# A change to a kernel

A Trainium2 kernel in Tile for eight cores. Each change is traced through the code before it is run; then its result is given, and at the end why.

## The inputs

From the reference program:

~~~python
kernel_name = 'mk_xattn_ffn_d1_seqx_r8_48dec6'
~~~

The reference program's inputs, by name, type and shape, before any split over the cores:

~~~text
x: bfloat16 [64, 64, 128]
ctx_1024: bfloat16 [64, 64, 128]
L0_xattn_Wq: bfloat16 [128, 128]
L0_xattn_bq: bfloat16 [128]
L0_xattn_Wk: bfloat16 [128, 128]
L0_xattn_bk: bfloat16 [128]
L0_xattn_Wv: bfloat16 [128, 128]
L0_xattn_bv: bfloat16 [128]
L0_xattn_Wo: bfloat16 [128, 128]
L0_xattn_bo: bfloat16 [128]
L0_ffn_gate_w: bfloat16 [8, 128]
L0_ffn_w1: bfloat16 [8, 128, 448]
L0_ffn_w2: bfloat16 [8, 448, 128]
L0_ffn_w3: bfloat16 [8, 128, 448]
~~~

## The kernel

This version passes the check below.

~~~python
import ml_dtypes
import numpy as np
import concourse.bass as bass
import concourse.tile as tile
from concourse import mybir
from concourse.libnrt import (
    PhysicalAddress,
    get_dma_mask_from_physical,
    logical_to_physical_core_id,
)
BF = mybir.dt.bfloat16
F32 = mybir.dt.float32
ALU = mybir.AluOpType
ACTF = mybir.ActivationFunctionType
AX = mybir.AxisListType
ENG = mybir.EngineType
NP = 4
EPS = 1e-5
CAP = 20
SCALE = float(1.0 / np.sqrt(8.0))
def input_shard_spec():
    eight = ("core_a", "core_b", "hbm")
    return {"x": (eight, None, None), "ctx_1024": (eight, None, None)}
def _constants():
    i = np.arange(128)
    ident = np.eye(128, dtype=np.float32)
    tri = ((i[:, None] // 64 == i[None, :] // 64) & (i[:, None] <= i[None, :])).astype(np.float32)
    qmask = ((i[:, None] // 8) % 8 == np.arange(8)[None, :]).astype(np.float32)
    slot = np.arange(40)
    mine = slot[None, :] // CAP == i[:, None] // 64
    code = np.where(mine, slot[None, :] % CAP + 1, -1).astype(np.float32)
    codes = np.repeat(code[:, :, None], 8, axis=2).reshape(128, 320)
    first = np.concatenate([ident, -ident, qmask], axis=1).astype(ml_dtypes.bfloat16)
    third = np.concatenate([tri, codes], axis=1).astype(ml_dtypes.bfloat16)
    return first, third
def kernel(tc, ins, outs):
    nc = tc.nc
    out = outs[0]
    V, S, G, T = nc.vector, nc.scalar, nc.gpsimd, nc.tensor
    first, third = _constants()
    c1_dram = nc.inline_tensor(first, name="consts_a")
    c3_dram = nc.inline_tensor(third, name="consts_b")
    with (
        tc.sbuf_pool(name="keep", bufs=1) as keep,
        tc.sbuf_pool(name="work", bufs=2) as work,
        tc.psum_pool(name="ps", bufs=1) as ps,
    ):
        turn = {}
        def bank(kind, shape, dt=F32):
            ids = {"sc": (0, 1), "st": (2, 3, 4), "m": (5, 6)}.get(kind, (kind,))
            n = turn.get(kind, 0)
            turn[kind] = n + 1
            k = ids[n % len(ids)]
            return ps.tile(shape, dt, tag=f"bank{k}", name=f"bank{k}")
        x_sb = keep.tile([128, NP, 128], BF, name="x_sb")
        c_sb = keep.tile([128, 2, 2, 128], BF, name="c_sb")
        c1 = keep.tile([128, 264], BF, name="c1")
        c3 = keep.tile([128, 128 + 320], BF, name="c3")
        w_sb = keep.tile([128, 4, 128], BF, name="w_sb")
        bias = keep.tile([128, 3], BF, name="bias")
        bo = keep.tile([1, 128], BF, name="bo")
        gw = keep.tile([8, 128], BF, name="gw")
        w1 = keep.tile([128, 8, 512], BF, name="w1")
        w3 = keep.tile([128, 8, 512], BF, name="w3")
        w2 = keep.tile([128, 8, 4, 128], BF, name="w2")
        def tok(ap):
            return ap.rearrange("b s d -> (b s) d").rearrange("(p t) d -> t p d", t=128)
        def pairs(ap):
            return ap.rearrange("b s d -> (b s) d").rearrange("(h m y) d -> m h y d", m=128, y=2)
        xv, cv = tok(ins["x"]), pairs(ins["ctx_1024"])
        nc.sync.dma_start(out=c1[:], in_=c1_dram[:, :])
        nc.scalar.dma_start(out=c_sb[:], in_=cv)
        nc.sync.dma_start(out=w_sb[:, 1, :], in_=ins["L0_xattn_Wk"][:, :])
        nc.scalar.dma_start(out=x_sb[:, 0:1], in_=xv[:, 0:1])
        nc.sync.dma_start(out=bias[:, 1:2], in_=ins["L0_xattn_bk"][:].unsqueeze(1))
        nc.sync.dma_start(out=w_sb[:, 0, :], in_=ins["L0_xattn_Wq"][:, :])
        nc.sync.dma_start(out=bias[:, 0:1], in_=ins["L0_xattn_bq"][:].unsqueeze(1))
        nc.sync.dma_start(out=x_sb[:, 1:2], in_=xv[:, 1:2])
        nc.sync.dma_start(out=w_sb[:, 2, :], in_=ins["L0_xattn_Wv"][:, :])
        nc.sync.dma_start(out=x_sb[:, 2:4], in_=xv[:, 2:4])
        nc.sync.dma_start(out=w_sb[:, 3, :], in_=ins["L0_xattn_Wo"][:, :])
        nc.sync.dma_start(out=c3[:], in_=c3_dram[:, :])
        nc.sync.dma_start(out=bias[:, 2:3], in_=ins["L0_xattn_bv"][:].unsqueeze(1))
        nc.sync.dma_start(out=bo[:], in_=ins["L0_xattn_bo"][:].unsqueeze(0))
        nc.sync.dma_start(out=gw[:], in_=ins["L0_ffn_gate_w"][:, :])
        for h in range(2):
            e = slice(4 * h, 4 * h + 4)
            nc.sync.dma_start(out=w1[:, e, 0:448], in_=ins["L0_ffn_w1"][e].rearrange("e d f -> d e f"))
            nc.sync.dma_start(out=w3[:, e, 0:448], in_=ins["L0_ffn_w3"][e].rearrange("e d f -> d e f"))
            for q in range(4):
                nc.sync.dma_start(
                    out=w2[:, 4 * h + q, 0:3],
                    in_=ins["L0_ffn_w2"][4 * h + q, 0:384].rearrange("(c p) d -> p c d", p=128),
                )
            nc.sync.dma_start(
                out=w2[0:64, e, 3], in_=ins["L0_ffn_w2"][e, 384:448].rearrange("e p d -> p e d")
            )
        S.preload_act_table_set("natural_log_exp_and_others")
        ident = c1[:, 0:128]
        nident = c1[:, 128:256]
        qmask = c1[:, 256:264]
        tri = c3[:, 0:128]
        codes = c3[:, 128:448].rearrange("p (c e) -> p c e", e=8)
        warm = keep.tile([128, 512], BF, name="warm")
        eps = keep.tile([128, 1], F32, name="eps")
        vbd = keep.tile([128, 8, 8, 2, 9], BF, name="vbd")
        ones = keep.tile([128, 128], BF, name="ones")
        comb = keep.tile([128, NP, 8, 64], BF, name="comb")
        gbuf = [keep.tile([128, 2, 2, 64], BF, name=f"gbuf{k}") for k in range(6)]
        kmask = keep.tile([128, 8, 64], BF, name="kmask")
        x1f = keep.tile([128, NP, 128], F32, name="x1f")
        ebase = keep.tile([128, 16], F32, name="ebase")
        mhalf = keep.tile([128, 1], F32, name="mhalf")
        wT = keep.tile([128, 4, 128], BF, name="wT")
        cT = keep.tile([128, NP, 128], BF, name="cT")
        kT = keep.tile([128, NP, 128], BF, name="kT")
        kx = keep.tile([128, 8, 8, 64], BF, name="kx")
        qT = keep.tile([128, NP, 128], BF, name="qT")
        xT = keep.tile([128, NP, 128], BF, name="xT")
        xn = keep.tile([128, NP, 128], BF, name="xn")
        cb = keep.tile([128, 128], BF, name="cb")
        gT = keep.tile([128, 8], BF, name="gT")
        wqT, wkT, wvT, woT = (wT[:, n, :] for n in range(4))
        st1 = keep.tile([128, NP, 6], F32, name="st1")
        mv1 = keep.tile([128, NP, 2], F32, name="mv1")
        rs1 = keep.tile([128, NP], F32, name="rs1")
        x1 = keep.tile([128, NP, 128], BF, name="x1")
        xn2 = keep.tile([128, NP, 128], BF, name="xn2")
        lg = keep.tile([128, NP, 8], F32, name="lg")
        top = keep.tile([128, NP, 8], F32, name="top")
        sel = keep.tile([128, NP, 8], BF, name="sel")
        posk = keep.tile([128, NP, 8], BF, name="posk")
        disp = keep.tile([128, NP, 40, 8], BF, name="disp")
        xd = keep.tile([128, 2, 8, 2, 40], BF, name="xd")
        dl = keep.tile([128, NP, 8], F32, name="dl")
        ex = keep.tile([128, NP, 8], F32, name="ex")
        sm = keep.tile([128, NP], F32, name="sm")
        rsm = keep.tile([128, NP], F32, name="rsm")
        pr = keep.tile([128, NP, 8], BF, name="pr")
        cbT = keep.tile([128, 2, 8, 128], BF, name="cbT")
        ob = keep.tile([128, NP, 128], BF, name="ob")
        gath = keep.tile([128, 2, 8, 2, 128], BF, name="gath")
        def fills():
            V.memset(warm[:], 0.0)
            V.memset(eps[:], EPS)
            V.memset(mhalf[:], -0.5)
            V.memset(ebase[:], float(np.e))
            V.memset(vbd[:], 0.0)
            for j2 in range(2):
                V.memset(vbd[64 * j2 : 64 * j2 + 64, :, :, j2, 8:9], 1.0)
        def late_fills():
            G.memset(ones[:], 1.0)
            G.memset(cb[:], 0.0)
            for g in gbuf:
                G.memset(g[:], 0.0)
            G.memset(w1[:, :, 448:512], 0.0)
            G.memset(w3[:, :, 448:512], 0.0)
            G.memset(w2[64:128, :, 3], 0.0)
            G.memset(comb[:], 0.0)
        def keep_warm(n, cols=512):
            pz = bank(7, [128, 512])
            for k in range(n):
                T.matmul(pz[:, 0:cols], warm[:, 0:128], warm[:, 0:cols])
        def load_w(n):
            pw = bank("m", [128, 128], BF)
            T.transpose(pw[:], w_sb[:, n, :], ident)
            S.copy(wT[:, n], pw[:])
        def load_ctx(h, copy):
            pc = bank("m", [128, 2, 128], BF)
            for y in range(2):
                T.transpose(pc[:, y, :], c_sb[:, h, y, :], ident)
            copy(
                cT[:, 2 * h : 2 * h + 2].rearrange("d p (b y i) -> d (p b) y i", b=2, y=2),
                pc[:].rearrange("d y (b i) -> d b y i", b=4),
            )
        def keys(p0, p1):
            n = p1 - p0
            pk = bank("st", [128, n, 128])
            T.matmul(pk[:].rearrange("d p t -> d (p t)"), wkT, cT[:, p0:p1].rearrange("d p t -> d (p t)"))
            S.activation(kT[:, p0:p1], pk[:], ACTF.Identity, bias=bias[:, 1:2])
        def mask_keys(eng, p):
            return eng.tensor_tensor(
                kx[:, 2 * p : 2 * p + 2],
                kT[:, p].rearrange("d (b k) -> d b k", b=2).unsqueeze(2).broadcast_to([128, 2, 8, 64]),
                kmask[:].unsqueeze(1).broadcast_to([128, 2, 8, 64]),
                ALU.mult,
            )
        def stats1(p0, p1):
            for p in range(p0, p1):
                V.bn_stats(st1[:, p], x_sb[:, p, :])
                V.bn_aggr(mv1[:, p], st1[:, p])
            S.activation(rs1[:, p0:p1], mv1[:, p0:p1, 1], ACTF.Ln, bias=eps[:])
            S.activation(rs1[:, p0:p1], rs1[:, p0:p1], ACTF.Exp, scale=-0.5)
        def norm1(p):
            V.tensor_scalar(
                xn[:, p, :], x_sb[:, p, :], mv1[:, p, 0:1], rs1[:, p : p + 1], ALU.subtract, ALU.mult
            )
        def queries(p0, p1, kind="st"):
            n = p1 - p0
            px = bank("m", [128, n, 128], BF)
            for p in range(p0, p1):
                T.transpose(px[:, p - p0, :], xn[:, p, :], ident)
            S.copy(xT[:, p0:p1], px[:])
            pq = bank(kind, [128, n, 128])
            T.matmul(pq[:].rearrange("d p t -> d (p t)"), wqT, xT[:, p0:p1].rearrange("d p t -> d (p t)"))
            S.activation(qT[:, p0:p1], pq[:], ACTF.Identity, bias=bias[:, 0:1])
        def values():
            pv = bank("st", [128, 8, 8, 8])
            for b in range(8):
                cols = cT[:].rearrange("d p t -> d (p t)")[:, 64 * b : 64 * b + 64]
                for j2 in range(2):
                    T.matmul(
                        pv[64 * j2 : 64 * j2 + 64, b],
                        cols,
                        wvT.rearrange("d (h j e) -> d h j e", j=2, e=8)[:, :, j2],
                    )
            return pv
        def place_values(pv, b0, b1):
            for j2 in range(2):
                r = slice(64 * j2, 64 * j2 + 64)
                S.copy(vbd[r, b0:b1, :, j2, 0:8], pv[r, b0:b1])
        def out_bias():
            pcb = bank("m", [1, 128])
            T.matmul(pcb[:], bias[:, 2:3], woT)
            V.tensor_tensor(cb[0:1, :], pcb[:], bo[:], ALU.add)
            pg = bank("m", [128, 8], BF)
            T.transpose(pg[:], gw[:], ident[0:8, 0:8])
            V.tensor_copy(gT[:], pg[:])
        A = [dict() for p in range(NP)]
        def scores(p):
            a = A[p]
            a["sc"] = [bank("sc", [128, 8, 64]) for r in range(2)]
            for b2 in range(2):
                for r in range(2):
                    rows = slice(64 * r, 64 * r + 64)
                    T.matmul(
                        a["sc"][r][64 * b2 : 64 * b2 + 64],
                        qT[rows, p, 64 * b2 : 64 * b2 + 64],
                        kx[rows, 2 * p + b2].rearrange("d j k -> d (j k)"),
                    )
            a["mx"] = [work.tile([128, 8], BF, name=f"mx{r}", tag=f"mx{r}") for r in range(2)]
            a["pT"] = [work.tile([128, 4, 2, 64], BF, name=f"pT{r}", tag=f"pT{r}") for r in range(2)]
        def maxes(p, r):
            V.tensor_reduce(A[p]["mx"][r][:], A[p]["sc"][r][:], AX.X, ALU.max)
        def scores_t(p, spin=0):
            a = A[p]
            a["st"] = [bank("st", [128, 4, 2, 64]) for r in range(2)]
            for k in range(spin):
                T.matmul(a["st"][0][:].rearrange("k j b q -> k (j b q)"), warm[:, 0:128], warm[:])
            for jp in range(4):
                for b2 in range(2):
                    for r in range(2):
                        rows = slice(64 * r, 64 * r + 64)
                        T.matmul(
                            a["st"][r][:, jp, b2],
                            kx[rows, 2 * p + b2, 2 * jp : 2 * jp + 2].rearrange("d j k -> d (j k)"),
                            qT[rows, p, 64 * b2 : 64 * b2 + 64],
                            start=jp == 0 and b2 == 0,
                            stop=False,
                        )
        def less_max(p, r):
            a = A[p]
            for jp in range(4):
                for j2 in range(2):
                    h = 2 * jp + j2
                    T.matmul(
                        a["st"][r][64 * j2 : 64 * j2 + 64, jp],
                        a["mx"][r][:, h : h + 1].broadcast_to([128, 64]),
                        nident,
                        start=False,
                        stop=jp == 3,
                    )
        def expo(p, r):
            S.activation(A[p]["pT"][r][:], A[p]["st"][r][:], ACTF.Exp, scale=SCALE)
        def av(p, r):
            a = A[p]
            if r == 0:
                a["po"] = bank(7, [128, 8, 2, 9])
            for jp in range(4):
                for b2 in range(2):
                    T.matmul(
                        a["po"][64 * b2 : 64 * b2 + 64, 4 * r + jp],
                        a["pT"][r][:, jp, b2],
                        vbd[:, 2 * p + b2, 4 * r + jp].rearrange("k j d -> k (j d)"),
                    )
        def norm(p):
            a = A[p]
            rec = work.tile([128, 8, 2], F32, name="rec", tag="rec")
            V.reciprocal(rec[:], a["po"][:, :, :, 8])
            a["on"] = work.tile([128, 8, 2, 8], BF, name="on", tag="on")
            V.tensor_tensor(
                a["on"][:],
                a["po"][:, :, :, 0:8],
                rec[:].unsqueeze(3).broadcast_to([128, 8, 2, 8]),
                ALU.mult,
            )
        def turn_o(p, copy):
            a = A[p]
            pot = bank("m", [128, 128], BF)
            T.transpose(pot[:], a["on"][:].rearrange("q h j d -> q (h j d)"), ident)
            a["oT"] = work.tile([128, 128], BF, name="oT", tag="oT")
            copy(a["oT"][:], pot[:])
        def project(p, copy):
            py = bank("m", [128, 128])
            T.matmul(py[:], ident, x_sb[:, p, :], start=True, stop=False)
            T.matmul(py[:], ones[:], cb[:], start=False, stop=False)
            T.matmul(py[:], A[p]["oT"][:], woT, start=False, stop=True)
            copy(x1f[:, p, :], py[:])
            G.tensor_copy(x1[:, p, :], x1f[:, p, :])
        def stats2(p):
            a = A[p]
            st2 = work.tile([128, 6], F32, name="ln_st", tag="ln_st")
            a["mv"] = work.tile([128, 2], F32, name="ln_mv", tag="ln_mv")
            V.bn_stats(st2[:], x1f[:, p, :])
            V.bn_aggr(a["mv"][:], st2[:])
        def rstd2(p):
            a = A[p]
            a["rs"] = work.tile([128, 1], F32, name="ln_rs", tag="ln_rs")
            S.activation(a["rs"][:], a["mv"][:, 1:2], ACTF.Ln, bias=eps[:])
            S.activation(a["rs"][:], a["rs"][:], ACTF.Exp, scale=-0.5)
        def rstd2_pool(p):
            a = A[p]
            a["rs"] = work.tile([128, 1], F32, name="ln_rs", tag="ln_rs")
            V.tensor_scalar(a["rs"][:], a["mv"][:, 1:2], EPS, None, ALU.add)
            G.tensor_tensor(a["rs"][:], a["rs"][:], mhalf[:], ALU.pow)
        def norm2(p):
            a = A[p]
            V.tensor_scalar(
                xn2[:, p, :], x1f[:, p, :], a["mv"][:, 0:1], a["rs"][:], ALU.subtract, ALU.mult
            )
        def turn_x(p, copy):
            a = A[p]
            pxt = bank("m", [128, 128], BF)
            T.transpose(pxt[:], xn2[:, p, :], ident)
            a["x2T"] = work.tile([128, 128], BF, name="x2T", tag="x2T")
            copy(a["x2T"][:], pxt[:])
        def logits(p):
            plg = bank("m", [128, 8])
            T.matmul(plg[:], A[p]["x2T"][:], gT[:])
            V.tensor_copy(lg[:, p], plg[:])
            V.max(top[:, p, :], lg[:, p, :])
        sh = [128, 2, 8]
        def select(h):
            hp = slice(2 * h, 2 * h + 2)
            V.tensor_tensor(sel[:, hp], lg[:, hp], top[:, hp, 1:2].broadcast_to(sh), ALU.is_ge)
            ppos = bank("m", [128, 2, 8])
            T.matmul(ppos[:], tri, sel[:, hp])
            V.tensor_tensor(dl[:, hp], lg[:, hp], top[:, hp, 0:1].broadcast_to(sh), ALU.subtract)
            V.tensor_tensor(posk[:, hp], ppos[:], sel[:, hp], ALU.mult)
        def exp_probs(h):
            hp = slice(2 * h, 2 * h + 2)
            S.activation(ex[:, hp], dl[:, hp], ACTF.Exp)
        def exp_probs_pool(h):
            hp = slice(2 * h, 2 * h + 2)
            G.tensor_tensor(
                ex[:, hp].rearrange("t p e -> t (p e)"), ebase[:],
                dl[:, hp].rearrange("t p e -> t (p e)"), ALU.pow,
            )
        def slots(p):
            V.tensor_tensor(
                disp[:, p],
                posk[:, p].unsqueeze(1).broadcast_to([128, 40, 8]),
                codes,
                ALU.is_equal,
            )
        def dispatch(p):
            pd = bank("m", [128, 40, 8])
            T.matmul(pd[:], xn2[:, p, :], disp[:, p])
            S.copy(xd[:, p // 2, :, p % 2, :], pd[:].rearrange("d c e -> d e c"))
        def probs(h):
            hp = slice(2 * h, 2 * h + 2)
            V.tensor_reduce(sm[:, hp], ex[:, hp], AX.X, ALU.add)
            V.reciprocal(rsm[:, hp], sm[:, hp])
            V.tensor_tensor(pr[:, hp], ex[:, hp], rsm[:, hp].unsqueeze(2).broadcast_to(sh), ALU.mult)
            for p in (2 * h, 2 * h + 1):
                G.tensor_tensor(
                    comb[:, p, :, 0:40],
                    disp[:, p].rearrange("t c e -> t e c"),
                    pr[:, p].unsqueeze(2).broadcast_to([128, 8, 40]),
                    ALU.mult,
                )
        def combine_weights(h, kind):
            pct = bank(kind, [128, 8, 128], BF)
            for p2 in range(2):
                for e in range(8):
                    T.transpose(pct[64 * p2 : 64 * p2 + 64, e, :], comb[:, 2 * h + p2, e, :], ident)
            V.tensor_copy(cbT[:, h], pct[:])
        X = [dict() for k in range(16)]
        PF = [None, None]
        def residual(h):
            PF[h] = [bank(p2, [128, 128]) for p2 in range(2)]
            for p2 in range(2):
                T.matmul(PF[h][p2][:], ident, x1[:, 2 * h + p2, :], start=True, stop=False)
        def hidden(k):
            h, e = divmod(k, 8)
            a = X[k]
            a["h1"] = bank(2 + 2 * (k % 2), [128, 4, 80])
            a["h3"] = bank(3 + 2 * (k % 2), [128, 4, 80])
            rhs = xd[:, h, e].rearrange("d p c -> d (p c)")
            for c in range(4):
                T.matmul(a["h1"][:, c, :], w1[:, e, 128 * c : 128 * c + 128], rhs)
            for c in range(4):
                T.matmul(a["h3"][:, c, :], w3[:, e, 128 * c : 128 * c + 128], rhs)
        def gate(k):
            a = X[k]
            a["g"] = []
            for u in range(2):
                sl = work.tile([128, 2, 80], BF, name=f"sl{u}", tag=f"sl{u}")
                S.activation(sl[:], a["h1"][:, 2 * u : 2 * u + 2], ACTF.Silu)
                g = gbuf[2 * (k % 3) + u]
                V.tensor_tensor(
                    g[:, :, :, 0:40],
                    a["h3"][:, 2 * u : 2 * u + 2].rearrange("f k (p c) -> f k p c", p=2),
                    sl[:].rearrange("f k (p c) -> f k p c", p=2),
                    ALU.mult,
                )
                a["g"].append(g)
        def down(k):
            a, e = X[k], k % 8
            pe = bank(6 + k % 2, [128, 128])
            for c in range(4):
                T.matmul(
                    pe[:], a["g"][c // 2][:, c % 2].rearrange("f p c -> f (p c)"), w2[:, e, c, :],
                    start=c == 0, stop=c == 3,
                )
            a["eo"] = eos[k % 8]
            S.copy(a["eo"][:], pe[:])
        def combine(ks):
            for k in ks:
                h, e = divmod(k, 8)
                for p2 in range(2):
                    r = slice(64 * p2, 64 * p2 + 64)
                    T.matmul(PF[h][p2][:], cbT[r, h, e, :], X[k]["eo"][r, :], start=False, stop=e == 7)
        eos = [keep.tile([128, 128], BF, name=f"eo{k}") for k in range(8)]
        def finish(h):
            S.copy(ob[:, 2 * h, :], PF[h][0][:])
            V.tensor_copy(ob[:, 2 * h + 1, :], PF[h][1][:])
        rows = out.rearrange("b s d -> (b s) d").rearrange("(r h p t) d -> t h r p d", r=8, h=2, t=128)
        def gather(cc, h):
            arr = cc.sems[h]
            hp = slice(2 * h, 2 * h + 2)
            for arm in tc.SwitchCoreId([ENG.Pool, ENG.SP], n=256):
                rank = arm.logical % 8
                if rank == 0:
                    nc.sync.dma_start(out=rows[:, h, 0], in_=ob[:, hp])
                    inc = 0
                    for r in range(1, 8):
                        src = logical_to_physical_core_id(
                            arm.logical % 128 + r, arm.node_id_4 & 1, trn_type="TRN2"
                        )
                        inc += get_dma_mask_from_physical(src, arm.pa.phys).bit_count()
                    if h == 0:
                        cc.wait_entry_barrier(synchronizes=[gath[:]])
                    cc.wait_inc(arr, inc, acquire=[gath[:, h]])
                    for p in range(2):
                        nc.sync.dma_start(out=rows[:, h, 1:8, p], in_=gath[:, h, 1:8, p])
                else:
                    root = logical_to_physical_core_id(
                        arm.logical % 128 - rank, arm.node_id_4 & 1, trn_type="TRN2"
                    )
                    to = PhysicalAddress.from_phys(root, node_id=arm.node_id_4)
                    cc.remote_dma(
                        gath[:, h, rank], ob[:, hp], remote_sem=arr, pid=to.pnc, routing_id=to.rid,
                        dma_engine_mask=get_dma_mask_from_physical(arm.pa.phys, root),
                    )
        fills()
        MAN = {ENG.PE, ENG.Activation, ENG.DVE, ENG.Pool}
        with tc.manual_schedule(engines=MAN):
            keep_warm(5)
            keep_warm(1, 256)
            V.tensor_copy(kmask[:], qmask.unsqueeze(2).broadcast_to([128, 8, 64]))
            load_ctx(0, V.tensor_copy)
            load_w(1)
            keep_warm(1)
            stats1(0, 1)
            keys(0, 1)
            load_w(0)
            load_ctx(1, S.copy)
            keep_warm(2, 256)
            norm1(0)
            keys(1, 2)
            queries(0, 1)
            mask_keys(V, 0)
            stats1(1, 2)
            keep_warm(1, 256)
            mask_keys(V, 1)
            norm1(1)
            keys(2, 4)
            load_w(2)
            scores(0)
            keep_warm(2)
            queries(1, 2)
            scores_t(0, 1)
            maxes(0, 0)
            mask_keys(G, 2)
            mask_keys(G, 3)
            late_fills()
            pv = values()
            less_max(0, 0)
            expo(0, 0)
            place_values(pv, 0, 2)
            maxes(0, 1)
            stats1(2, 4)
            keep_warm(2)
            for i in range(NP):
                if i + 1 < NP:
                    scores(i + 1)
                less_max(i, 1)
                if i == 0:
                    norm1(2)
                    norm1(3)
                if i > 0:
                    norm(i - 1)
                if i > 1:
                    stats2(i - 2)
                    rstd2(i - 2)
                expo(i, 1)
                av(i, 0)
                if i == 0:
                    place_values(pv, 2, 8)
                    load_w(3)
                    queries(2, 4, "m")
                if i > 0:
                    turn_o(i - 1, S.copy)
                if i > 2:
                    logits(i - 3)
                if i + 1 < NP:
                    scores_t(i + 1, 1)
                    maxes(i + 1, 0)
                if i == 0:
                    out_bias()
                if i > 1:
                    norm2(i - 2)
                if i > 0:
                    project(i - 1, S.copy)
                if i > 1:
                    turn_x(i - 2, S.copy)
                if i + 1 < NP:
                    less_max(i + 1, 0)
                    maxes(i + 1, 1)
                    expo(i + 1, 0)
                av(i, 1)
            logits(1)
            norm(3)
            select(0)
            turn_o(3, V.tensor_copy)
            stats2(2)
            rstd2(2)
            exp_probs(0)
            S.preload_act_table_set("silu_and_others")
            slots(0)
            slots(1)
            project(3, V.tensor_copy)
            dispatch(0)
            dispatch(1)
            stats2(3)
            rstd2_pool(3)
            norm2(2)
            turn_x(2, S.copy)
            probs(0)
            logits(2)
            hidden(0)
            norm2(3)
            turn_x(3, V.tensor_copy)
            logits(3)
            select(1)
        with tc.collective(replica_groups=[list(range(8))], shared_outs=[gath[:]], sems=2) as cc:
            with tc.manual_schedule(engines=MAN):
                hidden(1)
                gate(0)
                slots(2)
                slots(3)
                exp_probs_pool(1)
                for k in range(16):
                    if k + 1 < 16:
                        gate(k + 1)
                    down(k)
                    if k + 2 < 16:
                        hidden(k + 2)
                    if k == 0:
                        dispatch(2)
                        dispatch(3)
                    if k == 2:
                        combine_weights(0, 0)
                        residual(0)
                    if k == 5:
                        combine(range(0, 4))
                        probs(1)
                    if k == 8:
                        combine(range(4, 8))
                        finish(0)
                    if k == 9:
                        combine_weights(1, 0)
                        residual(1)
                    if k == 13:
                        combine(range(8, 12))
                combine(range(12, 16))
                finish(1)
            gather(cc, 0)
            gather(cc, 1)
~~~

## The check

Each version is built for the chip and then run in the instruction-level simulator with its race detector on. The run must end, and the outputs must be finite and agree with the reference within bounds. A version can fail by a data race, a semaphore race, a deadlock, NaN or inf, wrong values, a read of memory that it has not written, or a refusal by the build. The simulator fills memory that was never written with NaN and refuses most reads of bytes that still belong to an earlier tile. Tile gives a tile its slot at its first write; tiles of one tag take their slots in the order in which the code first writes them, while other ready work may be reordered; a deadlock over slots is found when the kernel is built.

## Change 1, to the kernel above

~~~diff
--- before.py
+++ after.py
@@ -68,21 +68,20 @@
         def pairs(ap):
             return ap.rearrange("b s d -> (b s) d").rearrange("(h m y) d -> m h y d", m=128, y=2)
         xv, cv = tok(ins["x"]), pairs(ins["ctx_1024"])
+        nc.sync.dma_start(out=x_sb[:, 0:1], in_=xv[:, 0:1])
+        nc.scalar.dma_start(out=c_sb[:], in_=cv)
         nc.sync.dma_start(out=c1[:], in_=c1_dram[:, :])
-        nc.scalar.dma_start(out=c_sb[:], in_=cv)
         nc.sync.dma_start(out=w_sb[:, 1, :], in_=ins["L0_xattn_Wk"][:, :])
-        nc.scalar.dma_start(out=x_sb[:, 0:1], in_=xv[:, 0:1])
+        nc.sync.dma_start(out=w_sb[:, 0, :], in_=ins["L0_xattn_Wq"][:, :])
+        nc.gpsimd.dma_start(out=x_sb[:, 1:4], in_=xv[:, 1:4])
+        nc.gpsimd.dma_start(out=w_sb[:, 2, :], in_=ins["L0_xattn_Wv"][:, :])
+        nc.gpsimd.dma_start(out=w_sb[:, 3, :], in_=ins["L0_xattn_Wo"][:, :])
         nc.sync.dma_start(out=bias[:, 1:2], in_=ins["L0_xattn_bk"][:].unsqueeze(1))
-        nc.sync.dma_start(out=w_sb[:, 0, :], in_=ins["L0_xattn_Wq"][:, :])
         nc.sync.dma_start(out=bias[:, 0:1], in_=ins["L0_xattn_bq"][:].unsqueeze(1))
-        nc.sync.dma_start(out=x_sb[:, 1:2], in_=xv[:, 1:2])
-        nc.sync.dma_start(out=w_sb[:, 2, :], in_=ins["L0_xattn_Wv"][:, :])
-        nc.sync.dma_start(out=x_sb[:, 2:4], in_=xv[:, 2:4])
-        nc.sync.dma_start(out=w_sb[:, 3, :], in_=ins["L0_xattn_Wo"][:, :])
-        nc.sync.dma_start(out=c3[:], in_=c3_dram[:, :])
         nc.sync.dma_start(out=bias[:, 2:3], in_=ins["L0_xattn_bv"][:].unsqueeze(1))
         nc.sync.dma_start(out=bo[:], in_=ins["L0_xattn_bo"][:].unsqueeze(0))
         nc.sync.dma_start(out=gw[:], in_=ins["L0_ffn_gate_w"][:, :])
+        nc.sync.dma_start(out=c3[:], in_=c3_dram[:, :])
         for h in range(2):
             e = slice(4 * h, 4 * h + 4)
             nc.sync.dma_start(out=w1[:, e, 0:448], in_=ins["L0_ffn_w1"][e].rearrange("e d f -> d e f"))
@@ -157,14 +156,14 @@
             G.memset(w3[:, :, 448:512], 0.0)
             G.memset(w2[64:128, :, 3], 0.0)
             G.memset(comb[:], 0.0)
-        def keep_warm(n, cols=512):
-            pz = bank(7, [128, 512])
+        def keep_warm(n, cols=512, kind=7):
+            pz = bank(kind, [128, 512])
             for k in range(n):
                 T.matmul(pz[:, 0:cols], warm[:, 0:128], warm[:, 0:cols])
-        def load_w(n):
+        def load_w(n, copy):
             pw = bank("m", [128, 128], BF)
             T.transpose(pw[:], w_sb[:, n, :], ident)
-            S.copy(wT[:, n], pw[:])
+            copy(wT[:, n], pw[:])
         def load_ctx(h, copy):
             pc = bank("m", [128, 2, 128], BF)
             for y in range(2):
@@ -196,11 +195,16 @@
                 xn[:, p, :], x_sb[:, p, :], mv1[:, p, 0:1], rs1[:, p : p + 1], ALU.subtract, ALU.mult
             )
         def queries(p0, p1, kind="st"):
+            turn_q(p0, p1)
+            make_q(p0, p1, kind)
+        def turn_q(p0, p1):
             n = p1 - p0
             px = bank("m", [128, n, 128], BF)
             for p in range(p0, p1):
                 T.transpose(px[:, p - p0, :], xn[:, p, :], ident)
             S.copy(xT[:, p0:p1], px[:])
+        def make_q(p0, p1, kind="st"):
+            n = p1 - p0
             pq = bank(kind, [128, n, 128])
             T.matmul(pq[:].rearrange("d p t -> d (p t)"), wqT, xT[:, p0:p1].rearrange("d p t -> d (p t)"))
             S.activation(qT[:, p0:p1], pq[:], ACTF.Identity, bias=bias[:, 0:1])
@@ -215,10 +219,10 @@
                         wvT.rearrange("d (h j e) -> d h j e", j=2, e=8)[:, :, j2],
                     )
             return pv
-        def place_values(pv, b0, b1):
+        def place_values(pv, b0, b1, copy):
             for j2 in range(2):
                 r = slice(64 * j2, 64 * j2 + 64)
-                S.copy(vbd[r, b0:b1, :, j2, 0:8], pv[r, b0:b1])
+                copy(vbd[r, b0:b1, :, j2, 0:8], pv[r, b0:b1])
         def out_bias():
             pcb = bank("m", [1, 128])
             T.matmul(pcb[:], bias[:, 2:3], woT)
@@ -334,10 +338,13 @@
             T.transpose(pxt[:], xn2[:, p, :], ident)
             a["x2T"] = work.tile([128, 128], BF, name="x2T", tag="x2T")
             copy(a["x2T"][:], pxt[:])
-        def logits(p):
-            plg = bank("m", [128, 8])
-            T.matmul(plg[:], A[p]["x2T"][:], gT[:])
-            V.tensor_copy(lg[:, p], plg[:])
+        def logits(p, note=True):
+            A[p]["lg"] = bank("m", [128, 8])
+            T.matmul(A[p]["lg"][:], A[p]["x2T"][:], gT[:])
+            if note:
+                note_logits(p)
+        def note_logits(p):
+            V.tensor_copy(lg[:, p], A[p]["lg"][:])
             V.max(top[:, p, :], lg[:, p, :])
         sh = [128, 2, 8]
         def select(h):
@@ -466,107 +473,111 @@
         fills()
         MAN = {ENG.PE, ENG.Activation, ENG.DVE, ENG.Pool}
         with tc.manual_schedule(engines=MAN):
+            vcopy = V.tensor_copy
             keep_warm(5)
+            stats1(0, 1)
+            V.tensor_copy(kmask[:], qmask.unsqueeze(2).broadcast_to([128, 8, 64]))
+            load_ctx(0, S.copy)
+            load_w(1, vcopy)
+            norm1(0)
             keep_warm(1, 256)
-            V.tensor_copy(kmask[:], qmask.unsqueeze(2).broadcast_to([128, 8, 64]))
-            load_ctx(0, V.tensor_copy)
-            load_w(1)
-            keep_warm(1)
-            stats1(0, 1)
+            load_w(0, vcopy)
             keys(0, 1)
-            load_w(0)
+            turn_q(0, 1)
             load_ctx(1, S.copy)
-            keep_warm(2, 256)
-            norm1(0)
+            keep_warm(1, 256)
+            make_q(0, 1)
+            mask_keys(V, 0)
             keys(1, 2)
-            queries(0, 1)
-            mask_keys(V, 0)
-            stats1(1, 2)
+            stats1(1, 4)
+            keys(2, 4)
             keep_warm(1, 256)
-            mask_keys(V, 1)
-            norm1(1)
-            keys(2, 4)
-            load_w(2)
             scores(0)
             keep_warm(2)
-            queries(1, 2)
-            scores_t(0, 1)
+            scores_t(0)
             maxes(0, 0)
+            norm1(1)
+            turn_q(1, 2)
+            load_w(2, vcopy)
+            make_q(1, 2)
+            maxes(0, 1)
+            mask_keys(V, 1)
             mask_keys(G, 2)
             mask_keys(G, 3)
             late_fills()
-            pv = values()
             less_max(0, 0)
             expo(0, 0)
-            place_values(pv, 0, 2)
-            maxes(0, 1)
-            stats1(2, 4)
-            keep_warm(2)
+            pv = values()
+            place_values(pv, 0, 2, S.copy)
+            norm1(2)
+            norm1(3)
+            turn_q(2, 4)
+            make_q(2, 4, "m")
             for i in range(NP):
                 if i + 1 < NP:
                     scores(i + 1)
                 less_max(i, 1)
-                if i == 0:
-                    norm1(2)
-                    norm1(3)
                 if i > 0:
                     norm(i - 1)
+                expo(i, 1)
                 if i > 1:
-                    stats2(i - 2)
-                    rstd2(i - 2)
-                expo(i, 1)
+                    norm2(i - 2)
                 av(i, 0)
                 if i == 0:
-                    place_values(pv, 2, 8)
-                    load_w(3)
-                    queries(2, 4, "m")
+                    place_values(pv, 2, 8, vcopy)
+                    load_w(3, vcopy)
                 if i > 0:
                     turn_o(i - 1, S.copy)
-                if i > 2:
-                    logits(i - 3)
+                if i > 1:
+                    turn_x(i - 2, S.copy)
                 if i + 1 < NP:
                     scores_t(i + 1, 1)
                     maxes(i + 1, 0)
-                if i == 0:
-                    out_bias()
-                if i > 1:
-                    norm2(i - 2)
+                else:
+                    keep_warm(1, 512, "m")
                 if i > 0:
                     project(i - 1, S.copy)
                 if i > 1:
-                    turn_x(i - 2, S.copy)
+                    logits(i - 2, False)
                 if i + 1 < NP:
                     less_max(i + 1, 0)
                     maxes(i + 1, 1)
                     expo(i + 1, 0)
+                if i == 0:
+                    out_bias()
+                if i > 1:
+                    note_logits(i - 2)
+                if i > 0:
+                    stats2(i - 1)
+                    rstd2(i - 1)
                 av(i, 1)
-            logits(1)
+            select(0)
+            keep_warm(1, 512, "st")
             norm(3)
-            select(0)
-            turn_o(3, V.tensor_copy)
-            stats2(2)
-            rstd2(2)
+            turn_o(3, vcopy)
             exp_probs(0)
             S.preload_act_table_set("silu_and_others")
+            norm2(2)
             slots(0)
             slots(1)
-            project(3, V.tensor_copy)
+            turn_x(2, S.copy)
+            keep_warm(1, 512, "st")
+            project(3, vcopy)
             dispatch(0)
             dispatch(1)
+            logits(2)
             stats2(3)
             rstd2_pool(3)
-            norm2(2)
-            turn_x(2, S.copy)
             probs(0)
-            logits(2)
+            keep_warm(1, 512, "st")
             hidden(0)
             norm2(3)
-            turn_x(3, V.tensor_copy)
+            turn_x(3, vcopy)
+            hidden(1)
             logits(3)
             select(1)
         with tc.collective(replica_groups=[list(range(8))], shared_outs=[gath[:]], sems=2) as cc:
             with tc.manual_schedule(engines=MAN):
-                hidden(1)
                 gate(0)
                 slots(2)
                 slots(3)
~~~

### Trace

1. The diff in order.
 - DMA loads: `x_sb[:, 0:1]` moves to `nc.sync` and goes first. `x_sb[:, 1:4]` becomes one load on `nc.gpsimd`, as do the loads of `w_sb` slots 2 and 3. `c3` goes last of the small loads.
 - `keep_warm` gains `kind`, and `load_w` and `place_values` gain `copy`.
 - `queries` splits into `turn_q` (one "m" tile) and `make_q` (one `kind` tile).
 - `logits` splits off `note_logits`, so the "m" tile lives longer.
 - Schedule: the prologue is reordered. In the loop, `norm2`, `turn_x`, `logits`, `stats2` and `rstd2` of earlier pairs move, and one filler uses "m". The tail gains fillers on "st", and `hidden(1)` moves from the collective block to a place before `logits(3)` and `select(1)`.

2. Loads. Is each byte of `x_sb` and `w_sb` still written? `x_sb` takes 0:1 and 1:4, `w_sb` takes slots 1, 0, 2 and 3, and `c3`, `bias`, `bo` and `gw` each remain once. None of the three Pool loads casts, since inputs and tiles are used at one dtype. The Trainium skill (DMA: Bandwidth & Descriptors) lets GpSimd issue plain copies. Readers of these tiles get tracked waits. Closed.

3. New operands. `vcopy` is `V.tensor_copy`, reading bf16 from PSUM into SBUF for `wT`. In `place_values` it reads fp32 PSUM. VectorE may read PSUM in any dtype, and each instruction has one tensor input. The filler `bank("m", [128, 512])` is 2048 bytes, exactly one bank. Legal.

4. Rotation of "m", where even numbers give bank 5 and odd give 6: load_ctx(0) 0, load_w(1) 1, load_w(0) 2, turn_q(0,1) 3, load_ctx(1) 4, turn_q(1,2) 5, load_w(2) 6, turn_q(2,4) 7, make_q(2,4) 8, load_w(3) 9, out_bias 10 and 11. Trip 1: turn_o(0) 12, project(0) 13. Trip 2: turn_o(1) 14, turn_x(0) 15, project(1) 16, logits(0) 17. Trip 3: turn_o(2) 18, turn_x(1) 19, filler 20, project(2) 21, logits(1) 22.

5. Does the held tile of `logits(i - 2, False)` block anything before `note_logits`? In trip 2, number 17 sits in bank 6. The following lines are `less_max(3, 0)`, `maxes(3, 1)` and `expo(3, 0)`, none of which takes an "m" tile; then DVE reads it. In trip 3, number 22 is noted before `select(0)` takes 23. This closes.

6. Rotation of "st" over banks 2, 3, 4: keys(0,1) 0, make_q(0,1) 1, keys(1,2) 2, keys(2,4) 3, scores_t(0) 4 and 5 (banks 3 and 4), make_q(1,2) 6 (bank 2), values 7 (bank 3). Is bank 3 free for `pv`? Its holder is `A[0]["st"][0]`, last read by `expo(0, 0)`, issued just before `values()`. `pv` is last read by `place_values(pv, 2, 8, vcopy)`. scores_t(1) takes 8 and 9 (banks 4 and 2), after `expo(0, 1)` and make_q. scores_t(2) takes 10 and 11 (banks 3 and 4), after `pv` and `expo(1, 0)`. scores_t(3) takes 12 and 13 (banks 2 and 3), after `expo(1, 1)` and `expo(2, 0)`. The fillers 14, 15, 16 take banks 4, 2, 3, with `expo(3, 0)` and `expo(3, 1)` already issued. No cycle.

7. Data order in the prologue. Pair 0's queries use `xn` 0, with `norm1(0)` before `turn_q(0, 1)`, and `wqT` from `load_w(0)`. `scores(1)` needs `kx` 2 and 3 from `mask_keys(V, 1)` and `qT` 1, both issued earlier. `scores_t(0)` lacks spin, but its first matmul per tile still has `start=True`. `av(0, 0)` reads `vbd` batches 0 and 1, placed by `place_values(pv, 0, 2, S.copy)`. Closed.

8. LN2. In trip 1, `project(0)` writes `x1f` 0 on ScalarE, then `stats2(0)` and `rstd2(0)` run, with `norm2(0)` in trip 2. `project(0)` needs `cb` from `out_bias` in trip 0. `ln_rs` has two slots, and number 2 follows the read of number 0 by `norm2(0)`. `norm2(2)` comes before `turn_x(2, S.copy)`. `rstd2(2)` and `exp_probs(0)` precede the Silu table load. Fine.

9. Tail, "m" continued: select(0) 23, turn_o(3) 24, turn_x(2) 25, project(3) 26, dispatch(0) 27, dispatch(1) 28, logits(2) 29, turn_x(3) 30 (bank 5), logits(3) 31 (bank 6), select(1) 32 (bank 5). Each up to 30 follows the reader of its predecessor in the same bank.

10. What does the moved `hidden(1)` take? `a["h1"] = bank(2 + 2 * (k % 2), ...)` gives bank 4 and `a["h3"] = bank(3 + 2 * (k % 2), ...)` gives bank 5. The tag is `f"bank{k}"`, so bank 5 is the same one-slot tag that "m" uses. `h3` is first written after number 30, whose reader `vcopy` in turn_x(3) is already issued, so `h3` gets the slot.

11. Who frees bank 5? The only reader of `X[1]["h3"]` is `gate(1)`, through `V.tensor_tensor(... a["h3"] ...)`. It is issued at `k == 0` of the expert loop, after `gate(0)`, `slots(2)`, `slots(3)` and `exp_probs_pool(1)`.

12. Who wants bank 5 before that? `select(1)` takes number 32, and `T.matmul(ppos[:], tri, sel[:, hp])` is its first write, following `hidden(1)` in PE order. It waits for the release of `h3`, so for `gate(1)`. On DVE, `V.tensor_tensor(posk[:, hp], ppos[:], sel[:, hp], ALU.mult)` waits for `ppos`. `slots(2)` reads `posk[:, 2]` and stands before `gate(1)` in the manual order of the second block. So `ppos` waits for `gate(1)`, `gate(1)` for `slots(2)`, `slots(2)` for `posk`, and `posk` for `ppos`.

13. Could the count be off by one and save it? Then `logits(3)` would fall on bank 5. `note_logits(3)` feeds `sel`, `posk` and `slots(2)`, which again stand ahead of `gate(1)`. Two consecutive "m" tiles cover both banks, so parity does not matter. Could the scheduler lift `gate(1)`? `MAN` holds DVE and PE, so neither order is free, and `slots(2)` also depends on the data. In the code before the change, `hidden(1)` came after `select(1)`, so `h3` took bank 5 once `posk` had read it.

14. Weighing: loads, PSUM operands, rotations up to number 31 and the data order hold. The cycle on the one slot of `bank5` is certain on every schedule and arises while slots are assigned, so the forecast is a deadlock found at build.

Verdict before the run: it deadlocks (chance of passing: 3 in 100).

### Result

The version deadlocked.

~~~text
concourse.bass_interp.DeadlockException: Deadlock detected!
Tile bank5_758 (needed by I-759, InstMatmult from kernel.py::354) is waiting for a slot of tag 'bank5' (without tag= or offset=, a tile's tag is its name) of pool 'ps' (bufs=1); all of that tag's slots are held by bank5_744.
If the tiles on a line above must be live at the same time, raise bufs= for their tag or give some of them another tag.
Core 0, ins I-761, InstTensorTensor from kernel.py::356 deadlocked waiting for instruction I-759, InstMatmult from kernel.py::354 to complete in instruction I-761
Core 0, ins I-774, InstTensorTensor from kernel.py::367 deadlocked waiting for instruction I-761, InstTensorTensor from kernel.py::356 to complete in instruction I-774
Core 0, ins I-775, InstTensorTensor from kernel.py::367 deadlocked waiting for instruction I-761, InstTensorTensor from kernel.py::356 to complete in instruction I-775
Core 0, ins I-775, InstTensorTensor from kernel.py::367 deadlocked waiting for instruction I-774, InstTensorTensor from kernel.py::367 to start in instruction I-775
Core 0, ins I-779, InstTensorTensor from kernel.py::418 deadlocked waiting for instruction I-775, InstTensorTensor from kernel.py::367 to start in instruction I-779
Core 0, ins I-782, InstTensorTensor from kernel.py::418 deadlocked waiting for instruction I-779, InstTensorTensor from kernel.py::418 to start in instruction I-782
Core 0, ins I-800, InstMatmult from kernel.py::375 deadlocked waiting for instruction I-774, InstTensorTensor from kernel.py::367 to complete in instruction I-800
Core 0, ins I-801, InstTensorCopy from kernel.py::376 deadlocked waiting for instruction I-800, InstMatmult from kernel.py::375 to complete in instruction I-801
Core 0, ins I-803, InstMatmult from kernel.py::375 deadlocked waiting for instruction I-775, InstTensorTensor from kernel.py::367 to complete in instruction I-803
Core 0, ins I-803, InstMatmult from kernel.py::375 deadlocked waiting
~~~

## Trying a fix

Steps 10 to 12 found this fault: bank5_744 is the `h3` of `hidden(1)`, bank5_758 is the `ppos` of `select(1)`, I-759 its matmul, I-761 the `posk` multiply, I-774 and I-775 `slots(2)` and `slots(3)`. I-779 and I-782 are the gate multiplies; the message is cut at I-803.

~~~diff
--- before.py
+++ after.py
@@ -574,7 +574,7 @@
             norm2(3)
             turn_x(3, vcopy)
-            hidden(1)
             logits(3)
             select(1)
+            hidden(1)
         with tc.collective(replica_groups=[list(range(8))], shared_outs=[gath[:]], sems=2) as cc:
             with tc.manual_schedule(engines=MAN):
~~~

`ppos`, number 32, now takes bank 5 after `turn_x(3)` is read, and `posk` frees it for `h3`. `hidden(1)` stays in the first block. Afterwards `dispatch(2)` takes number 33 on bank 6 behind the copy of `down(0)`, and `dispatch(3)` number 34 on bank 5 behind `gate(1)`; both readers are issued earlier. A race or wrong value hidden by the build failure remains possible, but the recounted rotations and data order show none. Chance of passing: 90 in 100.

The patched version passed the check.

The run confirms that `hidden(1)` behind `select(1)` removes the deadlock and that no hidden fault fails the check; the patched version was not run on a chip. The patch cures the fault by order. It gives up one part of the change, `hidden(1)` ahead of `logits(3)` and `select(1)`, so `h3` on bank 5 now follows the `posk` multiply. The loads, the split helpers and `hidden(1)` in the first block stay.

## Why change 1 failed

A tile holds its slot until its last use, as Tile releases tiles. With one slot per tag (`bufs=1`), that use must not stand, in the manual order, behind work that needs the next tile of the tag. The manual order is in the code, and the message shows the tag's one slot and its holder.

Before the change, `hidden(1)` followed `select(1)`, so no "m" tile waited behind `h3` until after `gate(1)`.

On a chip. The build stops while the instructions are being ordered, so no program exists and nothing reaches a chip.

The trace in hindsight. Steps 10 to 12 decided it: `h3` on the tag `bank5`, its release by `gate(1)`, and `slots(2)` ahead of `gate(1)`. The recount gives the same number 32 for `select(1)`.

Step 13 is false in "so `h3` took bank 5 once `posk` had read it". In the first kernel `select(1)` is "m" number 31, bank 6. Bank 5 was last held by number 30, the tile of `logits(3)`, read by `V.tensor_copy(lg[:, p], plg[:])`. `h3` waited for that copy. In the patched version `select(1)` is number 32, and there `h3` does follow the `posk` multiply on bank 5.

The failing run settles that the scheduler does not lift `gate(1)` over `slots(2)`.

To carry over. When a block whose PSUM tile is read only by a later call is moved ahead of rotating tiles under a manual order, count which one-slot tag each of them lands on, and check that the reader that frees the slot does not stand behind work that needs the blocked tile.
